# A change to a kernel

A Trainium2 kernel in raw Bass. Each change is traced through the code before it is run; then its result is given, and at the end why.

## The reference

~~~python
import numpy as np
import jax
import jax.numpy as jnp
def _softmax(x, axis=-1):
    return jax.nn.softmax(x, axis=axis)
def _gelu(x):
    return jax.nn.gelu(x, approximate=True)
def _silu(x):
    return jax.nn.silu(x)
def _sigmoid(x):
    return jax.nn.sigmoid(x)
def _layernorm(x, axis=-1, eps=1e-05):
    m = jnp.mean(x, axis=axis, keepdims=True)
    v = jnp.var(x, axis=axis, keepdims=True)
    return (x - m) / jnp.sqrt(v + eps)
def _scatter_add(tgt, idx, src, axis=0):
    return tgt.at[idx].add(src)
def _segment_sum(src, seg, n):
    return jax.ops.segment_sum(src, seg, n)
kernel_name = 'mk_macaron_d1_jaxref_r8_b718cc'
def setup_inputs(seed: int=0):
    np.random.seed(seed)
    _w = jnp.asarray
    def _L0_attn_setup():
        import jax, jax.numpy as jnp
        import numpy as np
        import math
        D_MODEL = 128
        N_HEADS = 16
        D_HEAD = D_MODEL // N_HEADS
        MAX_SEQ_LEN = 256
        BASE = 10000.0
        def _rope_tables(L):
            pos = jnp.arange(L, dtype=jnp.float32)[:, None]
            freqs = jnp.exp(-math.log(BASE) * jnp.arange(0, D_HEAD, 2, dtype=jnp.float32) / D_HEAD)
            angles = pos * freqs
            return (jnp.sin(angles), jnp.cos(angles))
        def _apply_rope(x, sin, cos):
            s = sin[None, :, None, :]
            c = cos[None, :, None, :]
            x_even, x_odd = (x[..., ::2], x[..., 1::2])
            rot_even = x_even * c - x_odd * s
            rot_odd = x_even * s + x_odd * c
            return jnp.stack([rot_even, rot_odd], axis=-1).reshape(x.shape)
        key = jax.random.key(seed)
        k0, k1, k2, k3, k4 = jax.random.split(key, 5)
        B, L = (2, 256)
        scale = 1.0 / math.sqrt(D_MODEL)
        return {'x': jax.random.normal(k0, (B, L, D_MODEL), dtype=jnp.float32), 'W_q': jax.random.normal(k1, (D_MODEL, D_MODEL), dtype=jnp.float32) * scale, 'W_k': jax.random.normal(k2, (D_MODEL, D_MODEL), dtype=jnp.float32) * scale, 'W_v': jax.random.normal(k3, (D_MODEL, D_MODEL), dtype=jnp.float32) * scale, 'W_o': jax.random.normal(k4, (D_MODEL, D_MODEL), dtype=jnp.float32) * scale}
    _L0_attn_in = _L0_attn_setup()
    def _L0_ffn_setup():
        import jax, jax.numpy as jnp
        import numpy as np
        B, S, H, F, E = (1, 256, 128, 256, 8)
        def _swiglu(x, wg, wu, wd):
            return jax.nn.silu(x @ wg.T) * (x @ wu.T) @ wd.T
        key = jax.random.key(seed)
        ks = jax.random.split(key, 8)
        sc = 1.0 / np.sqrt(H)
        scf = 1.0 / np.sqrt(F)
        return {'hidden_states': jax.random.normal(ks[0], (B, S, H), jnp.float32), 'gate_w': jax.random.normal(ks[1], (E, H), jnp.float32) * sc, 'shared_gate': jax.random.normal(ks[2], (F, H), jnp.float32) * sc, 'shared_up': jax.random.normal(ks[3], (F, H), jnp.float32) * sc, 'shared_down': jax.random.normal(ks[4], (H, F), jnp.float32) * scf, 'r_gate': jax.random.normal(ks[5], (E, F, H), jnp.float32) * sc, 'r_up': jax.random.normal(ks[6], (E, F, H), jnp.float32) * sc, 'r_down': jax.random.normal(ks[7], (E, H, F), jnp.float32) * scf}
    _L0_ffn_in = _L0_ffn_setup()
    _d = {'L0_attn_x': _L0_attn_in['x'], 'L0_attn_W_q': _L0_attn_in['W_q'], 'L0_attn_W_k': _L0_attn_in['W_k'], 'L0_attn_W_v': _L0_attn_in['W_v'], 'L0_attn_W_o': _L0_attn_in['W_o'], 'L0_ffn_gate_w': _L0_ffn_in['gate_w'], 'L0_ffn_shared_gate': _L0_ffn_in['shared_gate'], 'L0_ffn_shared_up': _L0_ffn_in['shared_up'], 'L0_ffn_shared_down': _L0_ffn_in['shared_down'], 'L0_ffn_r_gate': _L0_ffn_in['r_gate'], 'L0_ffn_r_up': _L0_ffn_in['r_up'], 'L0_ffn_r_down': _L0_ffn_in['r_down']}
    _x0 = _d['L0_attn_x']
    _d['L0_attn_x'] = jax.random.normal(jax.random.fold_in(jax.random.key(seed), 1), (8, 256, 128), dtype=_x0.dtype)
    del _x0
    return _d
def reference(L0_attn_x, L0_attn_W_q, L0_attn_W_k, L0_attn_W_v, L0_attn_W_o, L0_ffn_gate_w, L0_ffn_shared_gate, L0_ffn_shared_up, L0_ffn_shared_down, L0_ffn_r_gate, L0_ffn_r_up, L0_ffn_r_down):
    def _L0_attn_ref(x, W_q, W_k, W_v, W_o):
        import jax, jax.numpy as jnp
        import numpy as np
        import math
        D_MODEL = 128
        N_HEADS = 16
        D_HEAD = D_MODEL // N_HEADS
        MAX_SEQ_LEN = 256
        BASE = 10000.0
        def _rope_tables(L):
            pos = jnp.arange(L, dtype=jnp.float32)[:, None]
            freqs = jnp.exp(-math.log(BASE) * jnp.arange(0, D_HEAD, 2, dtype=jnp.float32) / D_HEAD)
            angles = pos * freqs
            return (jnp.sin(angles), jnp.cos(angles))
        def _apply_rope(x, sin, cos):
            s = sin[None, :, None, :]
            c = cos[None, :, None, :]
            x_even, x_odd = (x[..., ::2], x[..., 1::2])
            rot_even = x_even * c - x_odd * s
            rot_odd = x_even * s + x_odd * c
            return jnp.stack([rot_even, rot_odd], axis=-1).reshape(x.shape)
        B, L, _ = x.shape
        sin, cos = _rope_tables(L)
        q = (x @ W_q.T).reshape(B, L, N_HEADS, D_HEAD)
        k = (x @ W_k.T).reshape(B, L, N_HEADS, D_HEAD)
        v = (x @ W_v.T).reshape(B, L, N_HEADS, D_HEAD)
        q = _apply_rope(q, sin, cos)
        k = _apply_rope(k, sin, cos)
        scores = jnp.einsum('blhd,bshd->bhls', q, k) / math.sqrt(D_HEAD)
        weights = jax.nn.softmax(scores, axis=-1)
        out = jnp.einsum('bhls,bshd->blhd', weights, v).reshape(B, L, D_MODEL)
        return out @ W_o.T
    def _L0_ffn_ref(hidden_states, gate_w, shared_gate, shared_up, shared_down, r_gate, r_up, r_down):
        import jax, jax.numpy as jnp
        import numpy as np
        B, S, H, F, E = (1, 256, 128, 256, 8)
        def _swiglu(x, wg, wu, wd):
            return jax.nn.silu(x @ wg.T) * (x @ wu.T) @ wd.T
        b, s, h = hidden_states.shape
        x = hidden_states.reshape(-1, h)
        shared_out = _swiglu(x, shared_gate, shared_up, shared_down)
        logits = x @ gate_w.T
        top_id = jnp.argmax(logits, axis=-1)
        score = jax.nn.sigmoid(jnp.max(logits, axis=-1))
        xs = x * score[:, None]
        def body(acc, ws):
            wg, wu, wd, e = ws
            xe = jnp.where((top_id == e)[:, None], xs, 0.0)
            return (acc + _swiglu(xe, wg, wu, wd), None)
        acc0 = jnp.zeros_like(x)
        routed_out, _ = jax.lax.scan(body, acc0, (r_gate, r_up, r_down, jnp.arange(E)))
        return (shared_out + routed_out).reshape(b, s, h)
    x = L0_attn_x
    x = x + 0.5 * _L0_ffn_ref(_layernorm(x, axis=-1), L0_ffn_gate_w, L0_ffn_shared_gate, L0_ffn_shared_up, L0_ffn_shared_down, L0_ffn_r_gate, L0_ffn_r_up, L0_ffn_r_down)
    x = x + _L0_attn_ref(_layernorm(x, axis=-1), L0_attn_W_q, L0_attn_W_k, L0_attn_W_v, L0_attn_W_o)
    x = x + 0.5 * _L0_ffn_ref(_layernorm(x, axis=-1), L0_ffn_gate_w, L0_ffn_shared_gate, L0_ffn_shared_up, L0_ffn_shared_down, L0_ffn_r_gate, L0_ffn_r_up, L0_ffn_r_down)
    return x
_drawn_inputs = setup_inputs
def setup_inputs(seed=0):
    import zlib
    import numpy as np
    out = dict(_drawn_inputs(seed))
    spreads = {}
    factors = {}
    for name, (base, spread) in spreads.items():
        noise = np.random.default_rng([zlib.crc32(name.encode()), seed]).standard_normal(out[name].shape)
        drawn = base * np.exp(spread * noise) if base else spread * noise
        out[name] = jnp.asarray(drawn.astype(out[name].dtype))
    for name, factor in factors.items():
        out[name] = (out[name] * factor).astype(out[name].dtype)
    return out
~~~

## The kernel

This version passes the check below. Parts that the changes do not touch are left out, as marked.

~~~python
from contextlib import ExitStack
import concourse.bass as bass
from concourse import mybir
from concourse.alu_op_type import AluOpType as ALU
import numpy as np
ACT = mybir.ActivationFunctionType
AX = mybir.AxisListType
F32 = mybir.dt.float32
BF16 = mybir.dt.bfloat16
I32 = mybir.dt.int32
U32 = mybir.dt.uint32
P = 128
D = 128
B, L = 8, 256
H, DH = 16, 8
F = 256
E = 8
N = B * L
TILES = N // P
# ... lines 20 to 33 stand in the diff
KROWS = 64
MCOL = 6 * DH
QUADS = H // 4
def build(nc, x_in, wqkv_in, wo_in, wgate_in, shgu_in, shdn_in, rgu_in, rdn_in, tab_in, tabb_in, out):
    ctx = ExitStack()
    with ctx:
# ... lines 40 to 48 left out
        wgate = sb("wgate", [D, E], F32)
# ... lines 50 to 52 left out
        rdn = sb("rdn", [P, E * 2 * D], F32)
        tab = sb("tab", [P, TAB_COLS], F32)
        tabb = sb("tabb", [P, TABB_COLS], BF16)
        ident = tab[:, 0:P]
# ... lines 57 to 77 left out
        xnT = sb("xnT", [D, N], F32)
        top = sb("top", [P, TILES], F32)
# ... lines 80 to 83 left out
        tanh_half = sb("tanh_half", [P, TILES], F32)
# ... lines 85 to 106 left out
        rh = sb("rh", [P, 2, F], F32)
        rhT = sb("rhT", [P, 2, 2, P], F32)
        ys = sb("ys", [P, SLOT_TILES, D], F32)
# ... lines 110 to 117 left out
        xnT2 = sb("xnT2", [D, 2, L], F32)
# ... lines 119 to 124 left out
        kT = [sb(f"kT{u}", [P, H // 2, 2, L], BF16) for u in range(2)]
# ... lines 126 to 133 left out
        oT = sb("oT", [D, L], F32)
# ... lines 135 to 143 stand in the diff
        gate_loaded = sem("gate_loaded")
        tab_loaded, shw_loaded, rw_loaded, aw_loaded = (sem(n) for n in ("tab_loaded", "shw_loaded", "rw_loaded", "aw_loaded"))
        consts_set, slots_set, slots_cleared = sem("consts_set"), sem("slots_set"), sem("slots_cleared")
# ... lines 147 to 149 left out
        top_ready, tanh_ready, score_ready, onehot_ready = (sem(n) for n in ("top_ready", "tanh_ready", "score_ready", "onehot_ready"))
        rank_filled, slot_ready = sem("rank_filled"), sem("slot_ready")
        xs_ready, scattered = sems("xs_ready", 2), sems("scattered", 2)
        expert_ready = sem("expert_ready")
        sg_filled, su_filled, ssilu, sh_ready, sy_filled, sy_added = (sem(n) for n in ("sg_filled", "su_filled", "ssilu", "sh_ready", "sy_filled", "sy_added"))
        xg_loaded = sems("xg_loaded", len(LOADS))
        gT_filled, gT_copied, gu_filled, rsilu, rh_ready = (sem(n) for n in ("gT_filled", "gT_copied", "gu_filled", "rsilu", "rh_ready"))
        hT_filled, hT_copied, ry_filled, ys_ready = (sem(n) for n in ("hT_filled", "hT_copied", "ry_filled", "ys_ready"))
        y_scattered, y_loaded = sems("y_scattered", 2), sems("y_loaded", len(PIECES))
        ffn_added, out_stored = sem("ffn_added"), sem("out_stored")
        dve_step, pool_step = sem("dve_step"), sem("pool_step")
        uses = ["qa", "ka", "qkv0", "qkv1", "back", "mb", "qb", "kb", "oT", "wo", "ma", "xT"]
        lag = dict(qa=1, ka=1, qkv0=2, qkv1=2, back=-1, mb=0, qb=1, kb=1, oT=-1, wo=-1, ma=1, xT=3)
        filled = {n: sem("filled_" + n) for n in uses}
        emptied = {n: sem("emptied_" + n) for n in uses}
# ... lines 165 to 179 left out
        HH = H // 2
        AHEAD = 4
        class Turn:
            def __init__(self, i):
                self.i, self.u, self.v = i, i % 2, 1 - i % 2
                has = lambda k: 0 <= i + k < B
                self.e, self.m, self.pr, self.nx, self.nx2, self.f = (has(k) for k in (0, 1, 2, 3, 4, -1))
            def unit(self, n):
                k = n + H - HH + AHEAD
                b, half, k = (self.i + k // H, k % H // HH, k % HH)
                return (b, half, k) if 0 <= b < B else None
            def early(self, late):
                c = self.i - late - (B - CHUNKS)
                return c if 0 <= c < CHUNKS - 1 else None
# ... lines 194 to 200 stand in the diff
                turn(j, j % 2, lambda d, j=j: 0 <= j + d < SLOT_TILES)
        block = ctx.enter_context(nc.Block())
        @block.sync
        def _(sp):
            xv = x_in.rearrange("p (c i d) -> c p i d", i=CHUNK, d=D)
            sp.dma_start(x[:, 0:CHUNK, :], xv[0]).then_inc(x_loaded[0], 16)
            sp.dma_start(tab[:], tab_in).then_inc(tab_loaded, 16)
# ... lines 208 to 212 left out
            sp.dma_start(shdn[:], shdn_in).then_inc(shw_loaded, 16)
            sp.wait_ge(slots_set, 1)
            sp.dma_start(xs_slots, xg[:]).then_inc(slots_cleared, 16)
            sp.dma_start(rgu[:], rgu_in).then_inc(rw_loaded, 16)
            sp.dma_start(rdn[:], rdn_in).then_inc(rw_loaded, 16)
            sp.dma_start(wqkv[:], wqkv_in).then_inc(aw_loaded, 16)
            sp.dma_start(wo[:], wo_in).then_inc(aw_loaded, 16)
# ... lines 220 to 228 stand in the diff
                        sp.wait_ge(xg_loaded[k], 16)
                    sp.dma_start(xs_slots[:, :, D:ROW].bitcast(I32), spare[:].unsqueeze(2), allow_slow_non_contiguous=True).then_inc(slots_cleared, 16)
# ... lines 231 to 239 stand in the diff
                sp.wait_ge(ffn_added, TILES + i1)
                sp.dma_start(ov[:, i0:i1, :], x[:, i0:i1, :]).then_inc(out_stored, 16)
            sp.wait_ge(out_stored, 16 * len(PIECES))
        @block.gpsimd
        def _(pool):
            g = nc.gpsimd
            st = Steps(pool, pool_step)
            g.memset(neghalf[:], -0.5).then_inc(consts_set, 1)
            pool.wait_ge(consts_set, 1)
            def ffn_rstd(n, c):
                pool.wait_ge(ln_stats, n * CHUNKS + c + 1)
                s = slice(c * CHUNK, (c + 1) * CHUNK)
                st.link(g.tensor_scalar_add(rstd[:, s], meanvar[:, s, 1], EPS))
                g.tensor_tensor(rstd[:, s], rstd[:, s], neghalf[:, s], ALU.pow).then_inc(ln_rstd, 1)
# ... lines 254 to 262 stand in the diff
            def scatter_results(n):
                for j in range(SLOT_TILES):
                    pool.wait_ge(xg_loaded[LOAD_OF[j]], 16 * (n + 1))
# ... lines 266 to 288 stand in the diff
                    pool.wait_ge(s_reduced, H * b + HH * half + HH)
# ... lines 290 to 299 left out
                def rotate(t):
                    pool.wait_ge(roped, 2 * (i + 2) + t + 1)
                    g.tensor_tensor(rot[:, t, :], rc[:, t, :], rs[:, t, :], ALU.add).then_inc(rotated, 1)
# ... lines 303 to 321 left out
                def inverse_std():
                    pool.wait_ge(a_stats, i + 4)
                    st.link(g.tensor_scalar_add(rstd2[:, v, :], meanvar2[:, v, :, 1], EPS))
                    g.tensor_tensor(rstd2[:, v, :], rstd2[:, v, :], neghalf[:, 0:2], ALU.pow).then_inc(a_rstd, 1)
                def spread_values():
                    pool.wait_ge(emptied["qkv1"], i + 2)
                    if i >= 1:
# ... lines 329 to 344 stand in the diff
                if T.m:
# ... lines 346 to 351 stand in the diff
                    third(0)
# ... lines 353 to 363 stand in the diff
            a = nc.scalar
            def copy_chunk(n, c):
                act.wait_ge(xT_filled, n * CHUNKS + c + 1)
# ... lines 367 to 373 stand in the diff
                    a.activation(xs[:, i, 0:D], xn[:, i, :], ACT.Copy, scale=score[:, i:i + 1]).then_inc(xs_ready[b], 1)
            def ffn(n):
                def silu(c):
                    act.wait_ge(sg_filled, n * CHUNKS + c + 1)
                    if n * CHUNKS + c:
                        act.wait_ge(sh_ready, n * CHUNKS + c)
                    for k in range(2):
# ... lines 381 to 405 stand in the diff
                    act.wait_ge(gT_filled, r + j + 1)
                    a.copy(xgT[:, j % 2, :], gT_bank[j % 2][:, 0:P]).then_inc(gT_copied, 1)
                def turn(j, u, has):
                    if has(1):
# ... lines 410 to 412 left out
                        a.activation(rsg[:, 1 - u, :], gu_bank[1 - u][:, 0:F], ACT.Silu).then_inc(rsilu, 1)
                    if has(3):
                        copy_gT(j + 3)
                    if has(0):
# ... lines 417 to 423 stand in the diff
            def turn(T):
                i, u, v = T.i, T.u, T.v
                def exponentials(h):
# ... lines 427 to 429 left out
                    a.activation(probs[:, h % 8, :], stbank[st_bank(i, h)][:], ACT.Exp, scale=float(DH) ** -0.5).then_inc(exp_done, 1)
# ... lines 431 to 437 left out
                def copy_queries(name):
                    w, seq = (u, i) if name == "mb" else (v, i + 1)
# ... lines 440 to 489 left out
        def _(dve):
# ... lines 491 to 494 left out
            def moments(n, c):
                if n == 0:
                    dve.wait_ge(x_loaded[c], 16)
                else:
                    dve.wait_ge(emptied["wo"], 2 * c + 2)
                for i in range(c * CHUNK, (c + 1) * CHUNK):
                    ins = v_.bn_stats(stats[:, i, :], x[:, i, :])
                st.link(ins)
                for i in range(c * CHUNK, (c + 1) * CHUNK):
                    ins = v_.bn_aggr(meanvar[:, i, :], stats[:, i, :])
                ins.then_inc(ln_stats, 1)
            def normalise_chunk(n, c):
                dve.wait_ge(ln_rstd, n * CHUNKS + c + 1)
                for i in range(c * CHUNK, (c + 1) * CHUNK):
                    ins = normalise(xn[:, i, :], x[:, i, :], meanvar[:, i, 0:1], rstd[:, i:i + 1])
                    ins.then_inc(xn_ready, 1)
            def copy_chunk(n, c):
# ... lines 512 to 521 stand in the diff
                st.link(v_.tensor_tensor(is_top[:, s, :], lg, lg_all(top), ALU.is_equal))
                em8 = eminus8.unsqueeze(1).to_broadcast([P, w, E])
                st.link(v_.tensor_tensor(is_top[:, s, :], is_top[:, s, :], em8, ALU.mult))
                st.link(v_.tensor_reduce(first_top[:, s], is_top[:, s, :], AX.X, ALU.min))
# ... lines 526 to 536 stand in the diff
                flat = lambda a_: a_.rearrange("p s e -> p (s e)")
# ... lines 538 to 544 stand in the diff
                    st.link(v_.tensor_tensor(moved[:, 1], pages_to_start, by_e(flat(pages[:, 1:3, :]), 2 * E), ALU.mult))
                    st.link(v_.tensor_reduce(starts[:, 1:3, :], moved[:], AX.X, ALU.add))
                    st.note(v_.scalar_tensor_tensor(out=limit[:, 1:3, :], in0=pages[:, 1:3, :], scalar=float(P), in1=starts[:, 1:3, :], op0=ALU.mult, op1=ALU.add))
                else:
                    count = ranks[:, TILES, :].unsqueeze(2).to_broadcast([P, E, 16])
# ... lines 550 to 570 left out
            def ffn(n):
                def shared_hidden(c):
                    k0 = n * CHUNKS + c
                    dve.wait_ge(ssilu, 2 * k0 + 2)
                    if k0 >= 2:
                        dve.wait_ge(sy_filled, k0 - 1)
                    for k in range(2):
                        dve.wait_ge(su_filled, 2 * k0 + k + 1)
                        ins = v_.tensor_tensor(sh[:, c % 2, k, :], sgate[:, k, :], up_bank[k][:], ALU.mult)
                    ins.then_inc(sh_ready, 1)
                def shared_add(c):
                    dve.wait_ge(sy_filled, n * CHUNKS + c + 1)
                    s = slice(c * CHUNK, (c + 1) * CHUNK)
# ... lines 584 to 602 stand in the diff
                    normalise_chunk(n, CHUNKS - 1)
                    shared_hidden(1)
# ... lines 605 to 615 left out
                def turn(j, u, has):
                    if has(1):
                        dve.wait_ge(rsilu, r + j + 2)
                        if r + j >= 1:
                            dve.wait_ge(hT_filled, r + j)
# ... lines 621 to 627 stand in the diff
                        add_experts(n, k)
            def add_experts(n, k):
                i0, i1 = PIECES[k]
                if i0 == 0:
                    dve.wait_ge(sy_added, CHUNKS * (n + 1))
# ... lines 633 to 639 stand in the diff
                    h0 = 0 if name[1] == "a" else 4
                    dve.wait_ge(filled[name], seq + 1)
                    v_.tensor_copy(qT[w][:, h0:h0 + 4, :].rearrange("p r s -> p (r s)"),
                        work[uses.index(name) % 2][:].bitcast(BF16)).then_inc(emptied[name], 1)
# ... lines 644 to 649 left out
                def rope(t):
# ... lines 651 to 669 left out
                def moments_of(k, w):
                    dve.wait_ge(ffn_added, 2 * (i + k) + 2)
                    for t in range(2):
                        ins = v_.bn_stats(stats2[:, t, :], tile(2 * (i + k) + t))
                    st.link(ins)
# ... lines 675 to 684 stand in the diff
                    st.link(v_.reciprocal(rden[:], bk.rearrange("p (x c) -> p x c", x=16)[:, :, 16:18]))
# ... lines 686 to 691 left out
                    ins.then_inc(emptied["back"], 1)
                def normalise_batch():
                    dve.wait_ge(a_rstd, i + 4)
                    for t in range(2):
                        ins = normalise(xn2[:, v, t, :], tile(2 * (i + 3) + t), meanvar2[:, v, t, 0:1], rstd2[:, v, t:t + 1])
                        ins.then_inc(a_xn, 1)
# ... lines 698 to 707 stand in the diff
                    if i == B - 1 and n == 4:
                        copy_chunk(1, 0)
# ... lines 710 to 714 left out
                    if i == B - 1 and n == 14:
                        weigh(1, 0)
                        place(1, 0)
                    if n == 15 and T.early(0) is not None:
# ... lines 719 to 727 stand in the diff
                    if n == 5 and T.e:
                        copy_queries("mb")
                    if n == (11 if i == -1 else 7) and T.m:
                        copy_queries("qb")
# ... lines 732 to 746 stand in the diff
            dve.wait_ge(tab_loaded, 32)
# ... lines 748 to 754 left out
        def _(pe):
            t_ = nc.tensor
            def mm(o_, l, r, start=True, stop=True, **k):
                return t_.matmul(o_, l, r, start=start, stop=stop, **k)
            def turn_chunk(n, c):
                pe.wait_ge(xn_ready, (n * CHUNKS + c + 1) * CHUNK)
                if c >= 2:
                    pe.wait_ge(xT_copied, n * CHUNKS + c - 1)
                for i in range(CHUNK):
                    ins = t_.transpose(turned_bank(n, c)[:, i * P:(i + 1) * P], xn[:, c * CHUNK + i, :], ident)
                ins.then_inc(xT_filled, 1)
            def logits(n, c):
# ... lines 767 to 784 stand in the diff
                    ins = mm(rank[:, (i + 1) * E:].rearrange("p (i e) -> p i e", e=E), onesb,
                             oh[:, i:i + 1, :].to_broadcast([P, w, E]), start=False, stop=(i == s.stop - 1), skip_group_check=True)
                ins.then_inc(rank_filled, 1)
            def shared_gate(n, c, halves=range(2)):
                k0 = n * CHUNKS + c
                if k0:
                    pe.wait_ge(ssilu, 2 * k0)
                for k in halves:
# ... lines 793 to 803 stand in the diff
                pe.wait_ge(sh_ready, k0 + 1)
                if k0:
                    pe.wait_ge(sy_added, k0)
# ... lines 807 to 811 left out
            def ffn(n):
# ... lines 813 to 834 stand in the diff
                    shared_gate(n, 1)
                    shared_up(n, 1)
# ... lines 837 to 848 left out
                experts = [t_.snap(r_, min_val=0, max_val=E - 1) for r_ in expert_regs]
# ... lines 850 to 859 left out
                def turn(j, u, has):
                    if has(1):
# ... lines 862 to 864 left out
                        mm(gu_bank[1 - u][:], xgT[:, 1 - u, :], rgu[:, bass.ds(experts[j + 1] * (2 * F), 2 * F)]).then_inc(gu_filled, 1)
                    if has(3):
# ... lines 867 to 889 stand in the diff
                        seq = i - (back - at + len(uses) - 1) // len(uses) + lag[before_]
                        if 0 <= seq < B:
                            pe.wait_ge(emptied[before_], seq + 1)
                            break
                    return work[at % 2]
                def turn_parts(name):
# ... lines 896 to 898 left out
                    for pair in range(4):
                        for t in range(2):
                            h = h0 + 2 * pair
                            at = (2 * pair + t) * P
                            ins = t_.transpose(to[:, at:at + P], parts[w][:, t, q, h:h + 2, :].rearrange("p a c -> p (a c)"), identb)
                    ins.then_inc(filled[name], 1)
                def scores(b, half, k):
                    w, h0, at = b % 2, half * HH // 2, H * b + HH * half + k
# ... lines 907 to 935 left out
                def project(t):
                    w = work_bank(f"qkv{t}")
                    if t == 0:
                        pe.wait_ge(emptied["xT"], i + 3)
                    mm(w[:, 0:3 * D], xnT2[:, u, t * P:(t + 1) * P], wqkv[:]).then_inc(filled[f"qkv{t}"], 1)
# ... lines 941 to 952 left out
                def project_out():
# ... lines 954 to 957 left out
                    ins.then_inc(filled["wo"], 1)
                def turn_normalised():
                    w = work_bank("xT")
                    pe.wait_ge(a_xn, 2 * (i + 3) + 2)
# ... lines 962 to 967 stand in the diff
                    if T.unit(n):
                        scores(*T.unit(n))
                    if i == B - 1 and n == 4:
                        for c in range(2):
                            pe.wait_ge(s_reduced, H * B - 1 + c)
# ... lines 973 to 982 left out
                    if i == B and n == 6:
                        pe.wait_ge(pv_copied, B)
                        shared_up(1, 0)
                    if n == 0 and T.m:
                        pe.wait_ge(part3, 2 * (i + 1) + 2)
                        turn_parts("qa")
# ... lines 989 to 999 stand in the diff
# ... lines 1000 to 1017 left out
                    if n == 14 and T.nx:
                        turn_normalised()
                    if n == 15 and T.e:
# ... lines 1021 to 1030 stand in the diff
def tables():
# ... lines 1032 to 1071 left out
~~~

## The check

Each version is built for the chip and then run in the instruction-level simulator with its race detector on. The run must end, and the outputs must be finite and agree with the reference within bounds. A version can fail by a data race, a semaphore race, a deadlock, NaN or inf, wrong values, a read of memory that it has not written, or a refusal by the build. The simulator fills memory that was never written with NaN and refuses most reads of bytes that still belong to an earlier tile.

## Change 1, to the kernel above

~~~diff
--- before.py
+++ after.py
@@ -20,14 +20,14 @@
 CHUNK = 4
 CHUNKS = TILES // CHUNK
 SLOT_TILES = TILES + E - 1
-FIRST = 12
-STEP = (slice(0, FIRST), slice(FIRST, TILES))
+FIRST = (4, 12)
+STEP = [(slice(0, f), slice(f, TILES)) for f in FIRST]
 BEFORE_RSTD = 3
 HELD = 4
-SURE = FIRST - (E - 1)
+SURE = FIRST[1] - (E - 1)
 LOADS = [(0, 2), (2, SURE), (SURE, 8), (8, 12), (12, 16), (16, 20), (20, SLOT_TILES)]
-HOME = FIRST + E - 1
-PIECES = [(0, 2), (2, 4), (4, 8), (8, FIRST), (FIRST, 14), (14, TILES)]
+HOME = [f + E - 1 for f in FIRST]
+PIECES = [(0, 2), (2, 4), (4, 8), (8, 12), (12, 14), (14, TILES)]
 LOAD_OF = [k for k, (j0, j1) in enumerate(LOADS) for j in range(j0, j1)]
 ROW = D + 1
 EPS = 1e-5
@@ -135,9 +135,12 @@
         bank = [ctx.enter_context(nc.psum_tensor(f"bank{i}", [P, 512], F32)) for i in range(8)]
         work, sbank, stbank, pvbank = bank[0:2], bank[2:4], bank[4:7], bank[7]
         gate_bank, up_bank, down_bank, rank_bank = bank[4:6], bank[6:8], bank[1], bank[2]
-        gT_bank, gu_bank, hT_bank, ry_bank = bank[4:6], bank[6:8], (bank[3], bank[0]), bank[1:3]
-        logits_of = (bank[3][:, 0:FIRST * E], bank[0][:, 0:(TILES - FIRST) * E])
+        gT_bank, gu_bank, hT_bank, ry_bank = bank[4:6], bank[6:8], bank[3], bank[2]
+        logits_bank = (bank[3], bank[0])
         rank = rank_bank[:, 0:(TILES + 1) * E]
+        def logits_of(n, b):
+            s = STEP[n][b]
+            return logits_bank[b][:, 0:(s.stop - s.start) * E]
         def turned_bank(n, c):
             return bank[2 * n + c % 2]
         x_loaded = sems("x_loaded", CHUNKS)
@@ -194,7 +197,7 @@
         def st_bank(i, h):
             return (H * i + h) % 3
         def attention(turn):
-            for i in range(-3, B + 1):
+            for i in range(-2, B + 1):
                 turn(Turn(i))
         def routed(turn):
             for j in range(-1, SLOT_TILES + 1):
@@ -220,9 +223,9 @@
             for n in range(2):
                 for k, (j0, j1) in enumerate(LOADS):
                     if k == 0:
-                        sp.wait_ge(scattered[0], 16 * FIRST * (n + 1))
-                    if j0 == SURE:
-                        sp.wait_ge(scattered[1], 16 * (TILES - FIRST) * (n + 1))
+                        sp.wait_ge(scattered[0], 16 * sum(FIRST[:n + 1]))
+                    if j0 == (0, SURE)[n]:
+                        sp.wait_ge(scattered[1], 16 * sum(TILES - f for f in FIRST[:n + 1]))
                     sp.dma_start(xg[:, j0:j1, :], xs_slots[:, j0:j1, :]).then_inc(xg_loaded[k], 16)
                 if n == 0:
                     for k in range(len(LOADS)):
@@ -231,9 +234,9 @@
                 yv = y_dram[0:N, :].rearrange("(p i) d -> p i d", i=TILES)
                 for k, (i0, i1) in enumerate(PIECES):
                     if i0 == 0:
-                        sp.wait_ge(y_scattered[0], 16 * HOME * (n + 1))
-                    if i0 == FIRST:
-                        sp.wait_ge(y_scattered[1], 16 * (SLOT_TILES - HOME) * (n + 1))
+                        sp.wait_ge(y_scattered[0], 16 * sum(HOME[:n + 1]))
+                    if i0 == FIRST[n]:
+                        sp.wait_ge(y_scattered[1], 16 * sum(SLOT_TILES - h for h in HOME[:n + 1]))
                     sp.dma_start(yg[:, i0:i1, :], yv[:, i0:i1, :]).then_inc(y_loaded[k], 16)
             ov = out.rearrange("p (i d) -> p i d", d=D)
             for i0, i1 in PIECES:
@@ -254,9 +257,10 @@
             def scatter(n, b, tiles):
                 pool.wait_ge(slot_ready, 2 * n + b + 1)
                 pool.wait_ge(slots_cleared, 16 * (n + 1))
-                first, last = STEP[b].start, STEP[b].stop
+                first = STEP[n][b].start
+                done = sum(STEP[m][b].stop - STEP[m][b].start for m in range(n))
                 for i in tiles:
-                    pool.wait_ge(xs_ready[b], n * (last - first) + i - first + 1)
+                    pool.wait_ge(xs_ready[b], done + i - first + 1)
                     g.indirect_dma_start(
                         xs_dram, bass.IndirectOffsetOnAxis(ap=slot[:, i:i + 1], axis=0), xs[:, i, :], None,
                         bounds_check=SLOT_TILES * P - 1, oob_is_err=False).then_inc(scattered[b], 16)
@@ -266,23 +270,25 @@
                     pool.wait_ge(ys_ready, n * SLOT_TILES + j + 1)
                     g.indirect_dma_start(
                         y_dram, bass.IndirectOffsetOnAxis(ap=xg[:, j, D:ROW].bitcast(U32), axis=0), ys[:, j, :], None,
-                        bounds_check=N + SLOT_TILES * P - 1, oob_is_err=False).then_inc(y_scattered[int(j >= HOME)], 16)
+                        bounds_check=N + SLOT_TILES * P - 1, oob_is_err=False).then_inc(y_scattered[int(j >= HOME[n])], 16)
+                    if n == 0:
+                        beside_routed(j)
+            for u in range(2):
+                g.memset(kT[u][:].bitcast(F32), 0.0).then_inc(consts_set, 1)
             for c in range(CHUNKS):
                 ffn_rstd(0, c)
-            scatter(0, 0, range(FIRST))
-            scatter(0, 1, range(FIRST, TILES))
             for u in range(2):
-                g.memset(kT[u][:].bitcast(F32), 0.0).then_inc(consts_set, 1)
                 g.memset(vx[u][:], 0.0).then_inc(consts_set, 1)
                 g.memset(parts[u][:].bitcast(F32), 0.0).then_inc(consts_set, 1)
+            scatter(0, 0, range(FIRST[0]))
+            scatter(0, 1, range(FIRST[0], TILES))
             pool.wait_ge(consts_set, 7)
             for u in range(2):
                 v5 = vx[u][:].rearrange("p t (f s g) c -> p (t f) s g c", f=2, s=2)
                 for s_ in range(2):
                     g.memset(v5[:, :, s_, :, 16 + s_:17 + s_], 1.0).then_inc(consts_set, 1)
                 g.memset(parts[u][:, :, 1, :, MCOL:MCOL + 3], 1.0).then_inc(consts_set, 1)
-            scatter_results(0)
-            def turn(T):
+            def turn(T, piece=None):
                 i, u, v = T.i, T.u, T.v
                 def split_max(b, half):
                     w, h0 = b % 2, half * HH
@@ -329,16 +335,21 @@
                         pool.wait_ge(pv_done, 4 * i)
                     values(0)
                     values(1)
-                if i == -2:
+                if piece == "deviation":
                     inverse_std()
-                if T.pr:
+                    return
+                if piece is not None:
+                    rotate(piece)
+                    return
+                if T.pr and i > -2:
                     rotate(0)
                 if T.e:
                     split_max(i, 1)
+                if T.pr and i > -2:
+                    rotate(1)
                 if T.pr:
-                    rotate(1)
                     clear_max_parts()
-                if T.nx and i != -2:
+                if T.nx and i >= 0:
                     inverse_std()
                 if T.pr:
                     remainder(0)
@@ -346,6 +357,8 @@
                     spread_values()
                 if T.pr:
                     remainder(1)
+                if i == -1:
+                    inverse_std()
                 if T.m:
                     split_max(i + 1, 0)
                 if T.pr:
@@ -353,11 +366,21 @@
                     third(1)
                 if T.early(0) is not None:
                     ffn_rstd(1, T.early(0))
+            def beside_routed(j):
+                if j == 15:
+                    turn(Turn(-3), "deviation")
+                if j == 16:
+                    turn(Turn(-2), "deviation")
+                if j == 20:
+                    turn(Turn(-2), 0)
+                if j == 21:
+                    turn(Turn(-2), 1)
+            scatter_results(0)
             attention(turn)
             scatter(1, 0, range(BEFORE_RSTD))
             ffn_rstd(1, CHUNKS - 1)
-            scatter(1, 0, range(BEFORE_RSTD, FIRST))
-            scatter(1, 1, range(FIRST, TILES))
+            scatter(1, 0, range(BEFORE_RSTD, FIRST[1]))
+            scatter(1, 1, range(FIRST[1], TILES))
             scatter_results(1)
         @block.scalar
         def _(act):
@@ -367,7 +390,7 @@
                 a.copy(xnT[:, c * 512:(c + 1) * 512], turned_bank(n, c)[:]).then_inc(xT_copied, 1)
             def tanh(n, b):
                 act.wait_ge(top_ready, 2 * n + b + 1)
-                a.activation(tanh_half[:, STEP[b]], top[:, STEP[b]], ACT.Tanh, scale=0.5).then_inc(tanh_ready, 1)
+                a.activation(tanh_half[:, STEP[n][b]], top[:, STEP[n][b]], ACT.Tanh, scale=0.5).then_inc(tanh_ready, 1)
             def scale(n, b, tiles):
                 act.wait_ge(score_ready, 2 * n + b + 1)
                 for i in tiles:
@@ -381,25 +404,26 @@
                         ins = a.activation(sgate[:, k, :], gate_bank[k][:], ACT.Silu)
                         ins.then_inc(ssilu, 1)
                 if n == 0:
-                    for c in range(CHUNKS - 1):
-                        copy_chunk(n, c)
+                    copy_chunk(n, 0)
+                    copy_chunk(n, 1)
                     tanh(n, 0)
-                    scale(n, 0, range(HELD))
+                    copy_chunk(n, 2)
+                    scale(n, 0, range(FIRST[0]))
+                    copy_chunk(n, 3)
                     silu(0)
-                    copy_chunk(n, CHUNKS - 1)
-                    scale(n, 0, range(HELD, FIRST))
+                    tanh(n, 1)
                     silu(1)
-                    tanh(n, 1)
-                    scale(n, 1, range(FIRST, TILES))
+                    scale(n, 1, range(FIRST[0], 8))
                     silu(2)
+                    scale(n, 1, range(8, TILES))
                 else:
-                    scale(n, 0, range(HELD, FIRST))
+                    scale(n, 0, range(HELD, FIRST[1]))
                     silu(0)
                     silu(1)
                     copy_chunk(n, CHUNKS - 1)
                     tanh(n, 1)
                     silu(2)
-                    scale(n, 1, range(FIRST, TILES))
+                    scale(n, 1, range(FIRST[1], TILES))
                 silu(3)
                 r = n * SLOT_TILES
                 def copy_gT(j):
@@ -417,7 +441,7 @@
                         act.wait_ge(hT_filled, r + j + 1)
                         if r + j >= 2:
                             act.wait_ge(ry_filled, r + j - 1)
-                        a.copy(rhT[:, u, :, :].rearrange("p k s -> p (k s)"), hT_bank[u][:, 0:2 * P]).then_inc(hT_copied, 1)
+                        a.copy(rhT[:, u, :, :].rearrange("p k s -> p (k s)"), hT_bank[:, 0:2 * P]).then_inc(hT_copied, 1)
                 copy_gT(0)
                 copy_gT(1)
                 routed(turn)
@@ -512,10 +536,10 @@
                 dve.wait_ge(xT_filled, n * CHUNKS + c + 1)
                 v_.tensor_copy(xnT[:, c * 512:(c + 1) * 512], turned_bank(n, c)[:]).then_inc(xT_copied, 1)
             def choose(n, b):
-                s = STEP[b]
+                s = STEP[n][b]
                 w = s.stop - s.start
                 dve.wait_ge(lg_filled, 2 * n + b + 1)
-                lg = logits_of[b].rearrange("p (i e) -> p i e", e=E)
+                lg = logits_of(n, b).rearrange("p (i e) -> p i e", e=E)
                 lg_all = lambda a_: a_[:, s].unsqueeze(2).to_broadcast([P, w, E])
                 v_.tensor_reduce(top[:, s], lg, AX.X, ALU.max).then_inc(top_ready, 1)
                 dve.wait_ge(top_ready, 2 * n + b + 1)
@@ -526,11 +550,11 @@
                 st.link(v_.tensor_tensor(onehot[:, s, :], em8, lg_all(first_top), ALU.is_equal))
                 v_.tensor_copy(onehotb[:, s, :], onehot[:, s, :]).then_inc(onehot_ready, 1)
             def weigh(n, b):
-                s = STEP[b]
+                s = STEP[n][b]
                 dve.wait_ge(tanh_ready, 2 * n + b + 1)
                 v_.tensor_scalar(score[:, s], tanh_half[:, s], 0.5, 0.5, ALU.mult, ALU.add).then_inc(score_ready, 1)
             def place(n, b):
-                s = STEP[b]
+                s = STEP[n][b]
                 w = s.stop - s.start
                 by_tile = lambda a_: a_.unsqueeze(1).to_broadcast([P, w, E])
                 by_e = lambda a_, k: a_.unsqueeze(1).to_broadcast([P, E, k])
@@ -538,7 +562,7 @@
                 dve.wait_ge(rank_filled, 2 * n + b + 1)
                 ranks = rank.rearrange("p (i e) -> p i e", e=E)
                 if b == 0:
-                    count = ranks[:, FIRST, :].unsqueeze(1).unsqueeze(3).to_broadcast([P, 2, E, 16])
+                    count = ranks[:, FIRST[n], :].unsqueeze(1).unsqueeze(3).to_broadcast([P, 2, E, 16])
                     st.link(v_.tensor_tensor(over[:], count, limits.unsqueeze(2).to_broadcast([P, 2, E, 16]), ALU.is_ge))
                     st.link(v_.tensor_reduce(pages[:, 1:3, :], over[:], AX.X, ALU.add))
                     st.note(v_.tensor_tensor(moved[:, 0, :, E:2 * E], pages_to_start[:, :, E:2 * E], by_e(pages[:, 1, :], E), ALU.mult))
@@ -584,19 +608,22 @@
                     xc = x[:, s, :].rearrange("p i d -> p (i d)")
                     v_.scalar_tensor_tensor(out=xc, in0=down_bank[:], scalar=0.5, in1=xc, op0=ALU.mult, op1=ALU.add).then_inc(sy_added, 1)
                 if n == 0:
-                    for c in range(1, CHUNKS):
-                        moments(n, c)
-                        normalise_chunk(n, c - 1)
-                    normalise_chunk(n, CHUNKS - 1)
+                    moments(n, 1)
+                    normalise_chunk(n, 0)
+                    moments(n, 2)
+                    normalise_chunk(n, 1)
+                    moments(n, 3)
                     choose(n, 0)
+                    normalise_chunk(n, 2)
                     weigh(n, 0)
+                    normalise_chunk(n, 3)
                     place(n, 0)
-                    shared_hidden(0)
                     choose(n, 1)
                     weigh(n, 1)
+                    place(n, 1)
+                    shared_hidden(0)
                     shared_hidden(1)
                     shared_add(0)
-                    place(n, 1)
                 else:
                     moments(n, CHUNKS - 1)
                     shared_hidden(0)
@@ -621,7 +648,9 @@
                         v_.tensor_tensor(rh[:, 1 - u, :], rsg[:, 1 - u, :], gu_bank[1 - u][:, F:2 * F], ALU.mult).then_inc(rh_ready, 1)
                     if has(-1):
                         dve.wait_ge(ry_filled, r + j)
-                        v_.tensor_copy(ys[:, j - 1, :], ry_bank[1 - u][:, 0:D]).then_inc(ys_ready, 1)
+                        v_.tensor_copy(ys[:, j - 1, :], ry_bank[:, 0:D]).then_inc(ys_ready, 1)
+                    if n == 0:
+                        beside_routed(j)
                 routed(turn)
                 if n:
                     for k in range(len(PIECES)):
@@ -633,7 +662,7 @@
                 dve.wait_ge(y_loaded[k], 16 * (n + 1))
                 v_.scalar_tensor_tensor(out=x[:, i0:i1, :], in0=yg[:, i0:i1, :], scalar=0.5, in1=x[:, i0:i1, :],
                                         op0=ALU.mult, op1=ALU.add).then_inc(ffn_added, i1 - i0)
-            def turn(T):
+            def turn(T, piece=None):
                 i, u, v = T.i, T.u, T.v
                 def copy_queries(name):
                     w, seq = (u, i) if name == "mb" else (v, i + 1)
@@ -675,10 +704,6 @@
                     for t in range(2):
                         ins = v_.bn_aggr(meanvar2[:, w, t, :], stats2[:, t, :])
                     ins.then_inc(a_stats, 1)
-                if i == -3:
-                    add_experts(0, 0)
-                    moments_of(3, v)
-                    add_experts(0, 1)
                 def divide():
                     dve.wait_ge(filled["back"], i)
                     bk = work[uses.index("back") % 2][:]
@@ -698,10 +723,34 @@
                 def add_attention():
                     dve.wait_ge(filled["wo"], i)
                     v_.tensor_tensor(tile(2 * (i - 1), 2), work[uses.index("wo") % 2][:, 0:L], tile(2 * (i - 1), 2), ALU.add).then_inc(emptied["wo"], 1)
+                def copy_turned():
+                    dve.wait_ge(filled["xT"], i + 4)
+                    v_.tensor_copy(xnT2[:, v, :], work[uses.index("xT") % 2][:, 0:L]).then_inc(emptied["xT"], 1)
+                if piece == "rows":
+                    add_experts(0, i + 3)
+                    moments_of(3, v)
+                    return
+                if piece == "normalise":
+                    normalise_batch()
+                    return
+                if piece == "turned":
+                    copy_turned()
+                    return
+                if i == -2:
+                    rope(0)
+                    rope(1)
+                    copy_turned()
+                    return
+                if i == -1:
+                    rope(0)
+                    rope(1)
                 for n in range(H):
                     if T.unit(n):
                         maxima(*T.unit(n))
-                    if n == 13 and -2 <= i <= 1:
+                    if i == -1 and n == 9:
+                        add_experts(0, 2)
+                        moments_of(3, v)
+                    if n == 13 and -1 <= i <= 1:
                         add_experts(0, i + 4)
                     if n == (4 if i == B - 1 else 10) and T.early(1) is not None:
                         normalise_chunk(1, T.early(1))
@@ -719,9 +768,9 @@
                         moments(1, T.early(0))
                     if n == 1 and T.m:
                         copy_queries("qa")
-                    if n == 1 and T.pr:
+                    if n == 1 and T.pr and i >= 0:
                         rope(0)
-                    if n == (5 if i == -1 else 3) and T.pr:
+                    if n == 3 and T.pr and i >= 0:
                         rope(1)
                     if n == 4 and T.f:
                         divide()
@@ -732,15 +781,25 @@
                     if n == 10 and T.f:
                         dve.wait_ge(filled["oT"], i)
                         v_.tensor_copy(oT[:], work[uses.index("oT") % 2][:, 0:L]).then_inc(emptied["oT"], 1)
-                    if n == 10 and T.nx:
+                    if n == (13 if i == -1 else 10) and T.nx:
                         normalise_batch()
                     if n == 13 and T.f:
                         add_attention()
                     if n == 14 and T.nx:
-                        dve.wait_ge(filled["xT"], i + 4)
-                        v_.tensor_copy(xnT2[:, v, :], work[uses.index("xT") % 2][:, 0:L]).then_inc(emptied["xT"], 1)
+                        copy_turned()
                     if n == 15 and T.nx2:
                         moments_of(4, u)
+            def beside_routed(j):
+                if j == 16:
+                    turn(Turn(-3), "rows")
+                if j == 17:
+                    turn(Turn(-2), "rows")
+                if j == 19:
+                    turn(Turn(-3), "normalise")
+                if j == 20:
+                    turn(Turn(-2), "normalise")
+                if j == 21:
+                    turn(Turn(-3), "turned")
             st.note(v_.memset(moved[:, 0, :, 0:E], 0.0))
             st.link(v_.memset(xg[:], 0.0))
             moments(0, 0)
@@ -767,18 +826,18 @@
                 if n == 0 and c == 0:
                     pe.wait_ge(gate_loaded, 16)
                 pe.wait_ge(xT_copied, n * CHUNKS + c + 1)
-                b = int(c * CHUNK >= FIRST)
+                b = int(c * CHUNK >= FIRST[n])
                 for i in range(c * CHUNK, (c + 1) * CHUNK):
-                    at = (i - STEP[b].start) * E
-                    ins = mm(logits_of[b][:, at:at + E], xnT[:, i * P:(i + 1) * P], wgate[:])
-                if (c + 1) * CHUNK == STEP[b].stop:
+                    at = (i - STEP[n][b].start) * E
+                    ins = mm(logits_of(n, b)[:, at:at + E], xnT[:, i * P:(i + 1) * P], wgate[:])
+                if (c + 1) * CHUNK == STEP[n][b].stop:
                     ins.then_inc(lg_filled, 1)
             def count(n, b):
                 pe.wait_ge(onehot_ready, 2 * n + b + 1)
                 if b:
                     pe.wait_ge(slot_ready, 2 * n + 1)
                 oh = onehotb[:]
-                s = STEP[b]
+                s = STEP[n][b]
                 mm(rank[:, s.start * E:s.stop * E], upper, oh[:, s, :].rearrange("p i e -> p (i e)"), start=(b == 0), stop=False, skip_group_check=True)
                 for i in range(s.start, s.stop):
                     w = TILES - i
@@ -793,11 +852,11 @@
                     ins = mm(gate_bank[k][:], shgu[:, k * P:(k + 1) * P], xnT[:, c * 512:(c + 1) * 512])
                 if k:
                     ins.then_inc(sg_filled, 1)
-            def shared_up(n, c):
+            def shared_up(n, c, halves=range(2)):
                 k0 = n * CHUNKS + c
                 if k0:
                     pe.wait_ge(sh_ready, k0)
-                for k in range(2):
+                for k in halves:
                     mm(up_bank[k][:], shgu[:, F + k * P:F + (k + 1) * P], xnT[:, c * 512:(c + 1) * 512]).then_inc(su_filled, 1)
             def shared_down(n, c):
                 k0 = n * CHUNKS + c
@@ -813,22 +872,22 @@
                 if n == 0:
                     pe.wait_ge(tab_loaded, 32)
                     turn_chunk(n, 0)
+                    logits(n, 0)
                     turn_chunk(n, 1)
-                    logits(n, 0)
+                    logits(n, 1)
+                    count(n, 0)
                     turn_chunk(n, 2)
-                    logits(n, 1)
+                    turn_chunk(n, 3)
                     logits(n, 2)
+                    logits(n, 3)
                     pe.wait_ge(shw_loaded, 32)
-                    shared_gate(n, 0, [0])
-                    count(n, 0)
-                    shared_gate(n, 0, [1])
-                    shared_up(n, 0)
-                    turn_chunk(n, 3)
-                    logits(n, 3)
+                    shared_gate(n, 0)
+                    shared_up(n, 0, [0])
+                    count(n, 1)
+                    shared_up(n, 0, [1])
                     shared_gate(n, 1)
                     shared_up(n, 1)
                     shared_down(n, 0)
-                    count(n, 1)
                     shared_gate(n, 2)
                 else:
                     pe.wait_ge(emptied["wo"], B)
@@ -867,23 +926,36 @@
                         turn_g(j + 3)
                     if has(0):
                         pe.wait_ge(rh_ready, r + j + 1)
+                        if r + j >= 1:
+                            pe.wait_ge(hT_copied, r + j)
                         for k in range(2):
-                            ins = t_.transpose(hT_bank[u][:, k * P:(k + 1) * P], rh[:, u, k * P:(k + 1) * P], ident)
+                            ins = t_.transpose(hT_bank[:, k * P:(k + 1) * P], rh[:, u, k * P:(k + 1) * P], ident)
                         ins.then_inc(hT_filled, 1)
                     if has(-1):
                         v = 1 - u
                         pe.wait_ge(hT_copied, r + j)
-                        if r + j >= 3:
-                            pe.wait_ge(ys_ready, r + j - 2)
+                        if r + j >= 2:
+                            pe.wait_ge(ys_ready, r + j - 1)
                         for k in range(2):
-                            ins = mm(ry_bank[v][:, 0:D], rhT[:, v, k, :], rdn[:, bass.ds(experts[j - 1] * (2 * D) + k * D, D)], start=(k == 0), stop=(k == 1))
+                            ins = mm(ry_bank[:, 0:D], rhT[:, v, k, :], rdn[:, bass.ds(experts[j - 1] * (2 * D) + k * D, D)], start=(k == 0), stop=(k == 1))
                         ins.then_inc(ry_filled, 1)
+                    if n == 0 and j == 20:
+                        pe.wait_ge(sy_added, CHUNKS)
+                        attention_turn(Turn(-3), "rows")
+                    if n == 0 and j == 22:
+                        pe.wait_ge(aw_loaded, 32)
+                        attention_turn(Turn(-2), "project")
                 turn_g(0)
                 turn_g(1)
                 routed(turn)
-            def turn(T):
+            def attention_turn(T, piece=None):
                 i, u, v = T.i, T.u, T.v
                 def work_bank(name):
+                    if i == -1:
+                        before_, seq = {"qkv0": ("qkv0", 0), "qkv1": ("xT", 1), "qa": ("qkv0", 1), "ka": ("qkv1", 1),
+                                        "qb": ("qa", 0), "kb": ("ka", 0), "ma": ("qb", 0), "xT": ("kb", 0)}[name]
+                        pe.wait_ge(emptied[before_], seq + 1)
+                        return work[uses.index(name) % 2]
                     at = uses.index(name)
                     for back in range(2, 3 * len(uses), 2):
                         before_ = uses[(at - back) % len(uses)]
@@ -962,6 +1034,19 @@
                     for t in range(2):
                         ins = t_.transpose(w[:, t * P:(t + 1) * P], xn2[:, v, t, :], ident)
                     ins.then_inc(filled["xT"], 1)
+                if piece == "rows":
+                    turn_normalised()
+                    return
+                if piece == "project":
+                    project(0)
+                    project(1)
+                    return
+                if i == -2:
+                    turn_normalised()
+                    return
+                if i == -1:
+                    project(0)
+                    project(1)
                 for n in range(H):
                     if T.e:
                         scores_t(n)
@@ -989,11 +1074,11 @@
                     if n == 1 and T.m:
                         pe.wait_ge(part3, 2 * (i + 1) + 2)
                         turn_parts("ka")
-                    if n == (1 if i == -1 else 3) and T.pr:
+                    if n == 3 and T.pr and i >= 0:
                         project(0)
                     if n == 3 and T.f:
                         values(i - 1, 3)
-                    if n == (5 if i == -1 else 3) and T.pr:
+                    if n == 3 and T.pr and i >= 0:
                         project(1)
                     if n == 4 and T.f:
                         turn_back()
@@ -1021,10 +1106,9 @@
                         values(i, 2)
             expert_regs = [pe.alloc_register(f"expert{k}") for k in range(SLOT_TILES)]
             ffn(0)
-            pe.wait_ge(aw_loaded, 32)
             for s_ in (gT_copied, rh_ready, hT_copied, ys_ready):
                 pe.wait_ge(s_, SLOT_TILES)
-            attention(turn)
+            attention(attention_turn)
             ffn(1)
 TAB_COLS = P + 4 * DH + 4 * E + 2 * E * E + E + SLOT_TILES + TILES + SLOT_TILES
 TABB_COLS = 3 * P
~~~

### Trace

1. Hunks in order.
   - Constants: `FIRST = (4, 12)`; `STEP`, `HOME = [11, 19]` become per-pass; `SURE` stays 5; `PIECES` unchanged in value.
   - PSUM: `hT_bank` becomes bank 3 alone, `ry_bank` bank 2 alone; `logits_of(n, b)` is a slice of bank 3 (b=0) or bank 0 (b=1), 8 columns per tile.
   - `attention` starts at -2.
   - sync: thresholds on `scattered` and `y_scattered` become sums.
   - gpsimd: `xs_ready` count, memset order, `beside_routed`, and pieces of `turn`.
   - scalar: new order of `copy_chunk`, `tanh`, `scale`, `silu`; one `hT_bank`.
   - vector: `choose`/`weigh`/`place` use `STEP[n][b]`; new order for n=0; `beside_routed`; pieces `rows`, `normalise`, `turned`.
   - tensor: `logits`, `count`, `shared_up(halves)`; new order for n=0; waits on `hT_copied` and `ys_ready`; attention pieces at j=20 and j=22; a `work_bank` table for i=-1.

2. Sync thresholds.
   - n=0: `scattered[0]` needs 16·4=64 and `scattered[1]` 16·12=192, both before the first load, since `(0, SURE)[0]` is 0.
   - n=1: each needs 16·16=256, at j0=0 and j0=5.
   - `y_scattered`: n=0 needs 176 at i0=0 and 192 at i0=4. n=1 needs 480 and 256.
   - The increments split at `j >= HOME[n]`, giving 11+12 and then 19+4. All agree.
   - Four tiles over eight experts occupy at most 4+7=11 slots, which matches `HOME[0]`.

3. Scatter counts. `done` for b=0, n=1 is 4, and for b=1 is 12. The ScalarEngine increments `xs_ready[0]` 4 times and `xs_ready[1]` 12 times in pass 0, so the last waits of pass 1 are 16 and 16. They match.

4. Does the first phase of pass 0 stall?
   - PE runs turn 0, logits 0, turn 1, logits 1, count 0, turn 2, turn 3, logits 2, logits 3, gate 0, half of up 0, count 1.
   - DVE runs `choose(n, 0)` after `normalise_chunk(n, 1)`, so `onehot_ready` 1 comes without chunk 2.
   - ScalarE copies chunks 0 and 1 before `tanh(n, 0)`, which needs only `top_ready` 1.
   - `choose(n, 1)` needs `lg_filled` 2, incremented in logits 3, ahead of gate 0 on PE.
   - `tanh(n, 1)` sits behind `silu(0)`, which needs `sg_filled` 1. PE issues that before count 1. No cycle appears.

5. Where do the logits of pass 0 lie, given the new split?
   - In `logits(0, 0)`, `b = int(0 >= 4)` is 0, so tiles 0–3 go to bank 3, columns 0–31.
   - In `logits(0, 1)`, `b = int(4 >= 4)` is 1. `at = (i - STEP[n][b].start) * E` gives 0, 8, 16, 24, so tiles 4–7 go to bank 0, columns 0–31.
   - Chunks 2 and 3 go to bank 0, columns 32–95.
   - `(c + 1) * CHUNK == STEP[n][b].stop` holds for c=0 (4) and c=3 (16), so two increments of `lg_filled`.

6. Who else writes bank 0 meanwhile?
   - `turned_bank(n, c)` returns `bank[2 * n + c % 2]`, which is bank 0 for (0, 0) and (0, 2), and bank 1 for (0, 1) and (0, 3).
   - `turn_chunk(0, 2)` transposes into `[:, i * P:(i + 1) * P]` for i=0..3, columns 0–511 of bank 0. It now stands after `logits(n, 1)` and `count(n, 0)`.
   - Its waits are `xn_ready` ≥ 12 and `xT_copied` ≥ 1. Neither concerns a reader of the logits.

7. Are tiles 4–7 read before that write?
   - The only reader is `choose(0, 1)`, behind `dve.wait_ge(lg_filled, 2)`.
   - The second increment hangs on the last matmul of `logits(0, 3)`, after `turn_chunk(0, 2)` in PE order.
   - The Trainium skill's TensorEngine page states that matmuls start and complete in program order, so the transposes always land over the logits first.
   - `logits(0, 2)` and `logits(0, 3)` rewrite only columns 32–95. Columns 0–31 therefore hold transposed `xn` of tile 8, tokens 0–31.
   - Before the change, the b=1 logits were chunk 3 only, after the last use of bank 0 by a transpose.

8. Could this be caught as a race instead?
   - Both writers are PE, in order.
   - `logits(0, 1)` waits for `xT_copied` ≥ 2, so the copy of chunk 0 out of bank 0 is over.
   - `copy_chunk(0, 2)` waits for `xT_filled` 3, and `logits(0, 2)` waits for `xT_copied` 3 before writing there.
   - The DVE read waits for `lg_filled`. Every pair is ordered, so the loss is silent.

9. What do the bytes become?
   - They are normalised activations, written and finite.
   - `top` becomes their maximum, `is_top` still finds an element equal to it, and `first_top` stays a valid expert number minus 8.
   - The counts cover every token, so slots and pages remain legal.
   - The 512 tokens of tiles 4–7 get an expert and a sigmoid score from another tile's features. About seven in eight go to a wrong expert. The error of 0.5 times the routed output enters `x` and is carried to the output.

10. Single banks in the routed part.
    - PE waits `hT_copied` ≥ r+j before rewriting bank 3, and `ys_ready` ≥ r+j-1 before rewriting bank 2.
    - At j=1 the transpose needs the copy of j=0. At j=2 the down product of slot 1 needs `ys_ready` 1, posted by DVE in its turn 1. Both advance.

11. Attention pieces.
    - DVE j=16 and 17 call `rows` and post `a_stats`, which Pool awaits after scattering slots 15 and 16, already made ready at the head of those same DVE turns.
    - DVE j=19 waits for `a_rstd` 1, PE j=20 for `a_xn` 2 and `sy_added` 4 (bank 1 was `down_bank`), DVE j=21 for `filled["xT"]`, and PE j=22 for `emptied["xT"]` 1.
    - Pool's `rotate(0)` after slot 20 waits for `roped` 1, posted by DVE after its routed loop, which needs no later Pool scatter.
    - The bodies of `rope` and `project`'s sources are partly left out. No cycle shows in what is printed.

12. Weighing. The overwrite of bank 0, columns 0–31, by `turn_chunk(0, 2)` is certain on every schedule, ordered and finite. The attention pieces carry only an unproven hang risk, and nothing printed gives a race or NaN. The run is expected to end with finite outputs far from the reference.

Verdict before the run: it gives wrong values (chance of passing: 3 in 100).

### Result

The version gave wrong values.

~~~text
output 0 (8, 256, 128): relative error 1.217e-01 (under 2e-2 is asked for); farthest at (2, 210, 126): 0.0808483362197876 for -1.8122401237487793
~~~

## Trying a fix

Step 7 found this fault: `turn_chunk(0, 2)` destroys the logits of tiles 4–7 in bank 0. The relative error 1.217e-01 fits, and the farthest token, 2·256 + 210 = 722, likely lies in tile 5. A repair must write those logits after chunk 2 leaves bank 0; `logits(n, 2)` already waits for that copy.

~~~diff
--- before.py
+++ after.py
@@ -875,9 +875,9 @@
                     logits(n, 0)
                     turn_chunk(n, 1)
-                    logits(n, 1)
                     count(n, 0)
                     turn_chunk(n, 2)
                     turn_chunk(n, 3)
                     logits(n, 2)
+                    logits(n, 1)
                     logits(n, 3)
                     pe.wait_ge(shw_loaded, 32)
~~~

`logits(n, 2)` waits for `xT_copied` 3, so chunk 2 has left bank 0 before `logits(n, 1)` writes columns 0–31, and no transpose follows there. `lg_filled` still reaches 2 on the last matmul of `logits(n, 3)`. `count(n, 0)` needs only the logits of chunk 0, so no wait cycle appears. The remaining risk is a second numerical fault in the new page placement or the attention pieces, hidden by the first one. Chance of passing: 88 in 100.

The patched version passed the check.

The pass confirms that the overwrite of the logits in bank 0 was the only fault the check could see; the patched version was not run on a chip. The moved line cures the fault, since the logits now follow the copy out of the bank. The forecast's "no transpose follows there" holds only up to the read: attention later transposes into `work[0]`. Its "A repair must write those logits after chunk 2 leaves bank 0" is too strict: by the printed code, bank 3, columns 32–127, written after `count(n, 0)`, would also do, though this was not run.

## Why change 1 failed

A result in PSUM that is still needed must be read before the next write that replaces it, even when one engine issues both writes. The program order for matmuls on the TensorEngine page settles which write lands last, not that a reader came in between. The parent kernel was protected by `FIRST = 12`: bank 0 then held only chunk 3's logits, written after the last `turn_chunk` into bank 0. A chip would be harmed too, because the code fixes the order of issue.

The trace in hindsight. The forecast was right. Steps 5 to 7 decided it and hold, except the last sentence of step 7: before the change `hT_bank` was `(bank[3], bank[0])`, so the routed part still transposed into bank 0 later. Only the last `turn_chunk` there came before chunk 3's logits. Recounted: `scattered` 64 and 192, then 256 each; `y_scattered` 176 and 192, then 480 and 256; `xn_ready` 12; 4·128 = 512 tokens.

Step 9's "About seven in eight" is an estimate, not measured. Step 11 rested in part on bodies left out. Its open doubt, a hang through the attention pieces, is settled for the simulator: the failing version ran to its outputs, and the patched version keeps those pieces and passes. The trace named no second fault, and the patched run showed none.

To carry over. When a split point moves so that results stay longer in a PSUM bank shared with other writers, list every write to that bank in queue order between the first result and the wait its reader passes. In-order writes from one engine can lose data without any race report.
